# A change to a kernel

A Trainium2 kernel in raw Bass. Each change is traced through the code before it is run; then its result is given, and at the end why.

## The inputs

From the reference program:

~~~python
kernel_name = 'mk_conv_preact_d4_conv_nchw2048_r4_3a6150'
~~~

The reference program's inputs, by name, type and shape:

~~~text
x: float32 [4, 512, 16, 16]
L0_conv_w1: float32 [64, 512]
L0_conv_b1: float32 [64]
L0_conv_w2: float32 [64, 512]
L0_conv_b2: float32 [64]
L0_conv_w3: float32 [512, 512]
L0_conv_b3: float32 [512]
L0_conv_alpha: float32 [1]
L1_conv_conv_w: float32 [512, 512, 1, 9]
L1_conv_conv_b: float32 [512]
L1_conv_prelu_a: float32 []
L2_conv_w1: float32 [64, 512]
L2_conv_b1: float32 [64]
L2_conv_w2: float32 [64, 512]
L2_conv_b2: float32 [64]
L2_conv_w3: float32 [512, 512]
L2_conv_b3: float32 [512]
L2_conv_alpha: float32 [1]
L3_conv_W: float32 [512, 512, 9, 1]
L3_conv_b: float32 [512]
~~~

## The kernel

This version passes the check below. Parts that the changes do not touch are left out, as marked.

~~~python
from contextlib import ExitStack
import concourse.bass as bass
from concourse import mybir
from concourse.alu_op_type import AluOpType as ALU
F32 = mybir.dt.float32
BF16 = mybir.dt.bfloat16
ACT = mybir.ActivationFunctionType
AX_X = mybir.AxisListType.X
P = 128
N = 4
C = 512
K = C // P
T = 16
POS = T * T
PC = POS // P
D = C // 8
G = 32
CG = C // G
COLS = N * T
NC = N * K
EPS = 1e-5
B12_0, B3_0, AL_0, CB_1, PA_1, B12_2, B3_2, AL_2, CB_3, NPAR = 0, 1, 5, 6, 10, 11, 12, 16, 17, 21
SETS = 2
WARM_STATS = [9, 6, 12, 6]
# ... lines 25 to 36 stand in the diff
        self.mean = sem(f"mean_summed{l}")
        self.vadd = sem(f"set_variances_ready{l}")
        self.var = sem(f"var_summed{l}")
        self.gvar = sem(f"gvar_ready{l}")
        self.rstd = sem(f"rstd_ready{l}")
        self.neg = sem(f"mean_negated{l}")
        self.done = sem(f"norm_ready{l}")
class AttentionSems:
    def __init__(self, sem, l):
        self.xn_ready = sem(f"xn_ready{l}")
        self.xnT_mm = sem(f"xnT_mm{l}")
        self.xnT_copied = sem(f"xnT_copied{l}")
        self.e_mm = sem(f"e_mm{l}")
        self.e_ready = sem(f"e_ready{l}")
        self.a_mm = sem(f"a_mm{l}")
        self.r_ready = sem(f"r_ready{l}")
        self.s_mm = sem(f"s_mm{l}")
        self.nmx_ready = sem(f"nmx_ready{l}")
        self.exp_done = sem(f"exp_done{l}")
        self.p_ready = sem(f"p_ready{l}")
        self.pt_mm = sem(f"pt_mm{l}")
        self.pt_copied = sem(f"pt_copied{l}")
        self.o_mm = sem(f"o_mm{l}")
        self.rx_done = sem(f"rx_done{l}")
        self.x_done = sem(f"x_done{l}")
# ... lines 62 to 73 stand in the diff
        self.result = sem(f"last_strip_done{l}")
def preact_stack(nc, a):
    with ExitStack() as ctx:
        def sb(name, shape, dt=F32):
# ... lines 78 to 87 stand in the diff
        gavg = sb("gavg", [P, P])
        w12 = {l: sb(f"w12_{l}", [P, K, 2 * D]) for l in (0, 2)}
        w3 = {l: sb(f"w3_{l}", [P, K, C]) for l in (0, 2)}
        wc = {l: sb(f"wc_{l}", [P, K, C]) for l in (1, 3)}
        xw = sb("xw", [P, T, K, COLS])
        xh = sb("xh", [P, T, K, COLS])
        st = sb("st", [P, NC, SETS, 3])
        svar = sb("svar", [P, NC, SETS])
        dev = sb("dev", [P, NC, SETS])
        dev2 = sb("dev2", [P, NC, SETS])
        vadd = sb("vadd", [P, NC, SETS])
# ... lines 99 to 107 stand in the diff
        xnT = sb("xnT", [P, PC, C])
        e1 = sb("e1", [2 * D, POS])
        e2 = sb("e2", [2 * D, POS])
        prob = sb("prob", [P, PC, POS])
        probT = sb("probT", [P, PC, POS])
        mx = sb("mx", [P, PC])
        nmx = sb("nmx", [P, PC])
        rsum = sb("rsum", [P, PC])
        rrec = sb("rrec", [P, PC])
        rel = sb("rel", [P, K, POS])
# ... lines 118 to 129 stand in the diff
        s_small = sem("small_loaded")
        s_w12 = {l: sem(f"w12_loaded{l}") for l in (0, 2)}
# ... lines 132 to 137 stand in the diff
        att = {l: AttentionSems(sem, l) for l in (0, 2)}
        scan = {l: ScanSems(sem, l) for l in (1, 3)}
        s_dve = sem("vector_chain")
        image_rows = {0: xw, 2: xh}
# ... lines 142 to 148 stand in the diff
            first = K if l in (0, 2) else NC - K
            return [(0, first), (first, NC)]
        def images(engine, image):
            image(0, 0, first=True)
            with engine.Fori(0, (N - 2) // 2) as pair:
                image(pair * 2 + 1, 1)
                image(pair * 2 + 2, 0)
            image(N - 1, 1, last=True)
        def o_bank(m):
            return bank[(4, 4, 5, 6)[m]][:, (0, POS, 0, 0)[m]:(POS, 2 * POS, POS, POS)[m]]
        block = ctx.enter_context(nc.Block())
        @block.sync
        def _(sp):
            sp.dma_start(x0[:, 0, 0:K // 2], a["x"][:, 0, 0:K // 2]).then_inc(s_half[0], 16)
            sp.dma_start(gavg[:], a["gavg"]).then_inc(s_gavg, 16)
            sp.dma_start(par[:], a["par"]).then_inc(s_small, 16)
            sp.dma_start(ident[:], a["ident"]).then_inc(s_small, 16)
            sp.dma_start(w3[0][:], a["w3_0"]).then_inc(s_w3[0], 16)
            for n in range(1, N):
                sp.dma_start(x0[:, n], a["x"][:, n]).then_inc(s_x[n], 16)
            sp.dma_start(wc[1][:], a["wc1"]).then_inc(s_wc[1], 16)
            sp.dma_start(w12[2][:], a["w12_2"]).then_inc(s_w12[2], 16)
            sp.dma_start(w3[2][:], a["w3_2"]).then_inc(s_w3[2], 16)
            sp.dma_start(wc[3][:], a["wc3"]).then_inc(s_wc[3], 16)
            with sp.Fori(0, T - 1) as i:
                t = i * -1 + (T - 1)
# ... lines 175 to 189 stand in the diff
                pe.wait_ge(s.stats, c1)
                if l == 0 and r == 0:
                    pe.wait_ge(s_gavg, 16)
                nc.tensor.matmul(bank[4][:, 0:(c1 - c0) * SETS], gavg[:], st[:, c0:c1, :, 1],
                                 start=True, stop=True).then_inc(s.mean, 1)
            def group_variances(l, r):
                s = norm[l]
                c0, c1 = norm_rounds(l)[r]
                pe.wait_ge(s.vadd, r + 1)
                nc.tensor.matmul(bank[5][:, 0:(c1 - c0) * SETS], gavg[:], vadd[:, c0:c1],
                                 start=True, stop=True).then_inc(s.var, 1)
            def attention(l):
                s = att[l]
                pe.wait_ge(s_w12[l], 16)
                def relu_branch(xn_s, m, done):
                    for k in range(K):
                        mm = nc.tensor.matmul(bank[2 + m // 2][:, m % 2 * POS:(m % 2 + 1) * POS],
                                              w3[l][:, k, m * P:(m + 1) * P], xn_s[:, k],
                                              start=(k == 0), stop=(k == K - 1))
                    if done:
                        mm.then_inc(s.a_mm, 1)
                if l == 0:
                    pe.wait_ge(s_small, 32)
                def image(n, h, first=False, last=False):
                    for k in range(K):
                        pe.wait_ge(s.xn_ready, n * K + k + 1)
                        mm = nc.tensor.matmul(bank[1][:, 0:POS], w12[l][:, k], xn[h][:, k],
                                              start=(k == 0), stop=(k == K - 1))
                    mm.then_inc(s.e_mm, 1)
                    if not first:
                        pe.wait_ge(s.x_done, n * K)
                    for pc in range(PC):
                        for k in range(K):
                            mm = nc.tensor.transpose(bank[6 + pc][:, k * P:(k + 1) * P],
                                                     xn[h][:, k, pc * P:(pc + 1) * P], ident[:])
                        mm.then_inc(s.xnT_mm, 1)
                    if first:
# ... lines 227 to 229 left out
                    for ic in range(PC):
                        rows = slice(ic * D, (ic + 1) * D)
                        mm = nc.tensor.matmul(scores[:, ic * POS:(ic + 1) * POS],
                                              e1[rows, ic * P:(ic + 1) * P], e2[rows], start=True, stop=True)
                    mm.then_inc(s.s_mm, 1)
                    if first:
                        group_means(l, 1)
                    if last:
                        group_means(l + 1, 0)
                    relu_branch(xn[h], 1, True)
                    if first:
                        group_variances(l, 1)
                    if last:
# ... lines 243 to 245 left out
                    for jc in range(PC):
                        for ic in range(PC):
                            mm = nc.tensor.transpose(bank[1 - jc][:, ic * P:(ic + 1) * P],
                                                     prob[:, ic, jc * P:(jc + 1) * P], ident[:])
                        mm.then_inc(s.pt_mm, 1)
                    relu_branch(xn[h], 3, True)
                    pe.wait_ge(s.xnT_copied, (n + 1) * PC)
                    pe.wait_ge(s.pt_copied, (n + 1) * PC)
                    for m in range(K):
                        for jc in range(PC):
                            mm = nc.tensor.matmul(o_bank(m),
                                                  xnT[:, jc, m * P:(m + 1) * P], probT[:, jc],
                                                  start=(jc == 0), stop=(jc == PC - 1))
                        if m:
                            mm.then_inc(s.o_mm, 1)
# ... lines 261 to 291 stand in the diff
                keep_warm(WARM_VARIANCES[l])
            pe.wait_ge(s_zeros, 1)
            for l in range(0, 4, 2):
# ... lines 295 to 301 stand in the diff
            act.dma_start(w12[0][:], a["w12_0"]).then_inc(s_w12[0], 16)
            def attention(l, b12, b3):
                s = att[l]
                def image(n, h, first=False, last=False):
                    act.wait_ge(s.e_mm, n + 1)
                    for rows in (slice(0, D), slice(D, 2 * D)):
                        nc.scalar.activation(e1[rows], bank[1][0:D, 0:POS], ACT.Relu,
                                             bias=par[0:D, b12:b12 + 1]).then_inc(s.e_ready, 1)
                        nc.scalar.activation(e2[rows], bank[1][D:2 * D, 0:POS], ACT.Relu,
                                             bias=par[D:2 * D, b12:b12 + 1]).then_inc(s.e_ready, 1)
                    act.wait_ge(s.xnT_mm, n * PC + 1)
                    nc.scalar.copy(xnT[:, 0], bank[6]).then_inc(s.xnT_copied, 1)
                    act.wait_ge(s.nmx_ready, n + 1)
                    for ic in range(PC):
                        nc.scalar.activation(prob[:, ic], scores[:, ic * POS:(ic + 1) * POS], ACT.Exp,
                                             bias=nmx[:, ic:ic + 1], accum_out=rsum[:, ic:ic + 1])\
                            .then_inc(s.exp_done, 1)
                    def normalise_next():
                        act.wait_ge(norm[l].done, 2)
                        for k in range(K):
                            src, dst = image_in(l, n + 1)[:, k], xn[1 - h][:, k]
                            if l == 2:
                                dst = dst.rearrange("p (t j) -> p t j", t=T)
                            c = (n + 1) * K + k
                            nc.scalar.activation(dst, src, ACT.Identity, bias=nmr[:, bass.ds(c, 1)],
                                                 scale=rstd[:, bass.ds(c, 1)]).then_inc(s.xn_ready, 1)
                    for m in range(K):
                        if m == 0:
# ... lines 330 to 336 stand in the diff
                        nc.scalar.activation(rel[:, m], bank[2 + m // 2][:, m % 2 * POS:(m % 2 + 1) * POS],
                                             ACT.Relu, bias=par[:, b3 + m:b3 + m + 1]).then_inc(s.r_ready, 1)
                    if first:
                        normalise_next()
                    if last:
                        scan_inputs(l + 1, image_rows[l], 0, range(N - 1))
                images(act, image)
            def scan_inputs(l, xr, r, ns):
                act.wait_ge(scan[l].bias, r + 1)
                for n in ns:
                    for k in range(K):
                        c = n * K + k
# ... lines 349 to 359 stand in the diff
        def _(dve):
            chain = [0]
            def link(ins):
                chain[0] += 1
                ins.then_inc(s_dve, 1)
                dve.wait_ge(s_dve, chain[0])
            def column_stats(l, n, k, src):
                nc.vector.bn_stats(st[:, n * K + k].rearrange("p a b -> p (a b)"), src).then_inc(norm[l].stats, 1)
            def image_stats(l, n):
                for k in range(K):
                    if l == 0:
                        if n == 0 and k % (K // 2) == 0:
                            dve.wait_ge(s_half[k // (K // 2)], 16)
                        column_stats(0, n, k, x0[:, n, k])
                    else:
                        column_stats(2, n, k, xw[:, :, k, n * T:(n + 1) * T])
            def set_variances(l, r):
                s = norm[l]
                c0, c1 = norm_rounds(l)[r]
                dve.wait_ge(s.stats, c1)
                nc.vector.tensor_scalar(svar[:, c0:c1], st[:, c0:c1, :, 2], SETS / POS, EPS, ALU.mult, ALU.add)\
                    .then_inc(s_dve, 1)
                chain[0] += 1
                dve.wait_ge(s.mean, r + 1)
                link(nc.vector.reduce_sum(gmean[:, c0:c1], bank[4][:, 0:(c1 - c0) * SETS]
                                          .rearrange("p (c s) -> p c s", s=SETS), AX_X))
                link(nc.vector.tensor_tensor(dev[:, c0:c1], st[:, c0:c1, :, 1],
                                             gmean[:, c0:c1].unsqueeze(2).to_broadcast([P, c1 - c0, SETS]),
# ... lines 388 to 394 stand in the diff
                dve.wait_ge(s.var, r + 1)
                nc.vector.reduce_sum(gvar[:, c0:c1], bank[5][:, 0:(c1 - c0) * SETS]
                                     .rearrange("p (c s) -> p c s", s=SETS), AX_X).then_inc(s.gvar, 1)
            def normalise_first(l):
                dve.wait_ge(norm[l].done, 1)
                for k in range(K):
                    dst = xn[0][:, k]
                    if l == 2:
                        dst = dst.rearrange("p (t j) -> p t j", t=T)
                    nc.vector.tensor_scalar(dst, image_in(l, 0)[:, k], rstd[:, k:k + 1], nmr[:, k:k + 1],
                                            ALU.mult, ALU.add).then_inc(att[l].xn_ready, 1)
            def attention(l, alpha):
                s = att[l]
                def image(n, h, first=False, last=False):
                    dve.wait_ge(s.xnT_mm, n * PC + 2)
                    nc.vector.tensor_copy(xnT[:, 1], bank[7]).then_inc(s.xnT_copied, 1)
                    dve.wait_ge(s.s_mm, n + 1)
                    nc.vector.reduce_max(mx[:], scores.rearrange("p (c j) -> p c j", c=PC), AX_X)\
                        .then_inc(s.chain, 1)
                    dve.wait_ge(s.chain, n * 2 + 1)
                    nc.vector.tensor_scalar(nmx[:], mx[:], -1.0, None, ALU.mult).then_inc(s.nmx_ready, 1)
                    if first:
                        set_variances(l, 1)
                    if last:
                        set_variances(l + 1, 0)
                    dve.wait_ge(s.exp_done, (n + 1) * PC)
                    nc.vector.reciprocal(rrec[:], rsum[:]).then_inc(s.chain, 1)
# ... lines 422 to 428 stand in the diff
                    if last:
                        variances(l + 1, 0)
                    def add_residual(m):
# ... lines 432 to 443 stand in the diff
                        first_states(l + 1, image_rows[l])
                    for i, ms in enumerate(((0, 1), (2,), (3,))):
                        dve.wait_ge(s.o_mm, n * 3 + i + 1)
                        for m in ms:
# ... lines 448 to 454 stand in the diff
                images(dve, image)
            def first_states(l, xr):
                def strip(v):
                    return v[:, :, 0:(N - 1) * T].rearrange("p k (n j) -> p k n j", j=T)
                def wide(v):
                    return v[:, 0:(N - 1) * K].rearrange("p (n k) -> p k n", k=K).unsqueeze(3)\
                        .to_broadcast([P, K, N - 1, T])
                dve.wait_ge(norm[l].done, 1)
# ... lines 463 to 517 stand in the diff
                    for h in range(2):
                        step(i * 2 + 1 + h, i * 2 + 2 + h, 1 - h)
                dve.wait_ge(s.taken, T - 1)
                step(T - 1, T - 2, 1)
                with dve.Fori(0, (T - 4) // 2) as i:
                    last = i * -2 + (T - 3)
                    for h in range(2):
                        step(i * 2 + T + h, last + -h, h)
                step(2 * T - 4, 1, 0)
                step(2 * T - 3, 0, 1)
            def first_image(l):
                def stats(n):
                    if l == 0 and n:
                        dve.wait_ge(s_x[n], 16)
                    image_stats(l, n)
                stats(0)
                set_variances(l, 0)
                variances(l, 0)
                if l == 2:
                    stats(1)
# ... lines 538 to 585 stand in the diff
                pool.wait_ge(s.taken, 1)
                nc.gpsimd.tensor_tensor(inb[:, 0], inb[:, 0], xr[:, 0], ALU.add).then_inc(s.last_in, 1)
                with pool.Fori(0, (T - 2) // 2) as i:
                    for h in range(2):
                        t = i * 2 + 1 + h
                        for u in units:
                            pool.wait_ge(s.state[u], t + 1)
                        nc.gpsimd.tensor_tensor(inb[:, t], state[:, 1 - h], bias, ALU.add).then_inc(s.taken, 1)
                def add_state(j, t, h):
                    for u in units:
                        pool.wait_ge(s.state[u], j + 1)
                    nc.gpsimd.tensor_tensor(xr[:, t], xr[:, t], state[:, h], ALU.add).then_inc(s.taken, 1)
                add_state(T - 1, T - 1, 1)
                with pool.Fori(0, (T - 2) // 2) as i:
                    last = i * -2 + (T - 2)
                    for h in range(2):
# ... lines 602 to 612 stand in the diff
    from concourse.bass_utils import run_bass_kernel_spmd
    def col(v):
        return np.asarray(v).reshape(K, P).T
    def weight(w):
        w = np.asarray(w)
        return np.ascontiguousarray(w.T.reshape(K, P, w.shape[0]).transpose(1, 0, 2))
    def whole(v):
        return np.repeat(np.asarray(v).reshape(1, 1), P, axis=0)
    i = {k: np.asarray(v) for k, v in inputs.items()}
    par = np.concatenate(
        [np.concatenate([i["L0_conv_b1"], i["L0_conv_b2"]])[:, None], col(i["L0_conv_b3"]), whole(i["L0_conv_alpha"]),
         col(i["L1_conv_conv_b"]), whole(i["L1_conv_prelu_a"]),
# ... lines 625 to 627 left out
    arrays = {
        "x": np.ascontiguousarray(i["x"].reshape(N, K, P, T, T).transpose(2, 0, 1, 4, 3)).reshape(P, N, K, POS),
        "par": np.ascontiguousarray(par),
# ... lines 631 to 642 left out
    aps["out"] = nc.dram_tensor("result", (P, T, K, COLS), F32, kind="ExternalOutput").ap()
    preact_stack(nc, aps)
    r = run_bass_kernel_spmd(nc, [{f"in_{k}": v for k, v in arrays.items()}], core_ids=[0])
    out = r.results[0]["result"].reshape(P, T, K, N, T)
    return np.ascontiguousarray(out.transpose(3, 2, 0, 1, 4)).reshape(N, C, T, T)
~~~

## The check

Each version is built for the chip and then run in the instruction-level simulator with its race detector on. The run must end, and the outputs must be finite and agree with the reference within bounds. A version can fail by a data race, a semaphore race, a deadlock, NaN or inf, wrong values, a read of memory that it has not written, or a refusal by the build. The simulator fills memory that was never written with NaN and refuses most reads of bytes that still belong to an earlier tile.

## Change 1, to the kernel above

~~~diff
--- before.py
+++ after.py
@@ -25,12 +25,8 @@
 WARM_MEANS = [3, 3, 3, 3]
 WARM_VARIANCES = [11, 11, 9, 11]
 TILE = 64
-WIDTH = {1: 2, 3: 1}
-ORDER = {
-    1: [(0, 0), (0, 1), (1, 0), (1, 1), (0, 2), (1, 2), (2, 0), (2, 1), (3, 0), (3, 1),
-        (0, 3), (1, 3), (2, 2), (3, 2), (2, 3), (3, 3)],
-    3: [(0, 0), (0, 1), (0, 2), (1, 0), (1, 1), (2, 0), (2, 1), (3, 0), (3, 1),
-        (1, 2), (2, 2), (3, 2), (0, 3), (1, 3), (2, 3), (3, 3)]}
+ORDER = [(0, 0), (0, 1), (0, 2), (1, 0), (1, 1), (2, 0), (2, 1), (3, 0), (3, 1),
+         (1, 2), (2, 2), (3, 2), (0, 3), (1, 3), (2, 3), (3, 3)]
 class NormSems:
     def __init__(self, sem, l):
         self.stats = sem(f"stats_ready{l}")
@@ -62,12 +58,16 @@
         self.chain = sem(f"softmax_chain{l}")
 class ScanSems:
     def __init__(self, sem, l):
-        units = range(K // WIDTH[l])
+        units = range(K)
         self.scaled = sem(f"first_state_scaled{l}")
         self.bias = sem(f"input_bias{l}")
         self.inb = sem(f"inputs_ready{l}")
         self.y = [sem(f"products_done{l}_{u}") for u in units]
-        self.terms = [sem(f"low_lin_ready{l}_{u}") for u in units]
+        self.sloped = [sem(f"sloped_branch_ready{l}_{u}") for u in units]
+        self.summed = [sem(f"first_products_summed{l}_{u}") for u in units]
+        self.cleared = sem(f"banks_cleared{l}")
+        self.seeded = sem(f"inputs_in_banks{l}")
+        self.share = sem(f"input_share_ready{l}")
         self.state = [sem(f"state_ready{l}_{u}") for u in units]
         self.taken = sem(f"state_taken{l}")
         self.last_in = sem(f"last_input{l}")
@@ -78,10 +78,9 @@
             return ctx.enter_context(nc.sbuf_tensor(name, shape, dt))
         def sem(name):
             return ctx.enter_context(nc.semaphore(name))
-        pair01 = ctx.enter_context(nc.psum_tensor("banks01", [P, 2, 512], F32))
-        bank = [pair01[:, b] for b in range(2)] \
-            + [ctx.enter_context(nc.psum_tensor(f"bank{b}", [P, 512], F32))[:] for b in range(2, 8)]
-        scores = pair01.rearrange("p b c -> p (b c)")[:, 512 - POS:512 + POS]
+        banks = ctx.enter_context(nc.psum_tensor("banks", [P, 8, 512], F32))
+        bank = [banks[:, b] for b in range(8)]
+        scores = banks.rearrange("p b c -> p (b c)")[:, 512 - POS:512 + POS]
         x0 = sb("x0", [P, N, K, POS])
         par = sb("par", [P, NPAR])
         ident = sb("ident", [P, P])
@@ -99,9 +98,11 @@
         gmean = sb("gmean", [P, NC])
         gvar = sb("gvar", [P, NC])
         mhalf = sb("mhalf", [P, NC])
-        rstd = sb("rstd", [P, NC])
+        affine = sb("affine", [P, 2, NC])
+        rstd, nmr = affine[:, 0], affine[:, 1]
+        root = sb("root", [P, NC])
+        signed = sb("signed", [P, 2, NC])
         gneg = sb("gneg", [P, NC])
-        nmr = sb("nmr", [P, NC])
         zeros = sb("zeros", [P, 512], BF16)
         warm = sb("warm", [P, 1])
         xn = [sb(f"xn{s}", [P, K, POS]) for s in range(2)]
@@ -118,12 +119,16 @@
         rx = sb("rx", [P, K, POS])
         state = sb("state", [P, 2, K, COLS])
         inb = sb("inb", [P, T, K, COLS])
-        low = sb("low", [P, K, COLS])
-        lin = sb("lin", [P, K, COLS])
+        sloped = sb("sloped", [P, K, COLS])
+        share = sb("share", [P, 2, K, COLS])
         rest = sb("rest", [P, K, COLS])
         negb = sb("negb", [P, K])
         bmr = sb("bmr", [P, NC])
         oma = sb("oma", [P, 1])
+        sign = sb("sign", [P, 1])
+        signal = sb("signal", [P, 1])
+        signb = sb("signb", [P, K])
+        bent = sb("bent", [P, K])
         s_half = [sem(f"first_image_loaded{h}") for h in range(2)]
         s_x = [None] + [sem(f"x_loaded{n}") for n in range(1, N)]
         s_gavg = sem("gavg_loaded")
@@ -132,6 +137,7 @@
         s_w3 = {l: sem(f"w3_loaded{l}") for l in (0, 2)}
         s_wc = {l: sem(f"wc_loaded{l}") for l in (1, 3)}
         s_mhalf = sem("mhalf_set")
+        s_sign = sem("sign_set")
         s_zeros = sem("zeros_set")
         s_out = sem("out_stored")
         norm = [NormSems(sem, l) for l in range(4)]
@@ -142,7 +148,11 @@
         def image_in(l, n):
             if l == 0:
                 return x0[:, n]
-            return xw.rearrange("p w k (n h) -> p n k h w", n=N)[:, n]
+            return xw.rearrange("p w k (n h) -> p n k w h", n=N)[:, n]
+        def by_rows(l, v):
+            return v if l == 0 else v.rearrange("p (h w) -> p w h", w=T)
+        def in_order(l, v):
+            return v if l == 0 else v.rearrange("p (w h) -> p w h", h=T)
         def image_out(l, n):
             return image_rows[l].rearrange("p t k (n j) -> p n k t j", n=N)[:, n]
         def norm_rounds(l):
@@ -175,15 +185,15 @@
                 sp.wait_ge(scan[3].taken, i + T)
                 sp.dma_start(a["out"][:, t], xh[:, t]).then_inc(s_out, 16)
             for p in range(2):
-                sp.wait_ge(scan[3].result, (p + 1) * K // 2 // WIDTH[3])
+                sp.wait_ge(scan[3].result, (p + 1) * K // 2)
                 ks = slice(p * K // 2, (p + 1) * K // 2)
                 sp.dma_start(a["out"][:, 0, ks], xh[:, 0, ks]).then_inc(s_out, 16)
             sp.wait_ge(s_out, 16 * (T - 1 + 2))
         @block.tensor
         def _(pe):
-            def keep_warm(count):
+            def keep_warm(count, b=7):
                 for _ in range(count):
-                    nc.tensor.matmul(bank[7], zeros[:, 0:P], zeros[:], start=True, stop=True)
+                    nc.tensor.matmul(bank[b], zeros[:, 0:P], zeros[:], start=True, stop=True)
             def group_means(l, r):
                 s = norm[l]
                 c0, c1 = norm_rounds(l)[r]
@@ -261,31 +271,43 @@
                         if m == 1:
                             pe.wait_ge(s.r_ready, (n + 1) * K)
                 images(pe, image)
-            def scan_layer(l):
-                s, width = scan[l], WIDTH[l]
-                units = K // width
-                pe.wait_ge(s_wc[l], 16)
-                def step(q, h):
-                    seen = set()
-                    for j, (k, m) in enumerate(ORDER[l]):
-                        u, v = k // width, m // width
-                        first = all(o[1] // width != v for o in ORDER[l][:j])
-                        final = all(o[1] // width != v for o in ORDER[l][j + 1:])
-                        if u not in seen:
-                            pe.wait_ge(s.state[u], q + 1)
-                            seen.add(u)
-                        for c in range(0, P, TILE):
-                            mm = nc.tensor.matmul(
-                                bank[units * h + v][c:c + TILE, (m - v * width) * COLS:(m - v * width + 1) * COLS],
-                                wc[l][:, k, m * P + c:m * P + c + TILE], state[:, h, k],
-                                start=first, stop=final, skip_group_check=True)
-                        if final:
-                            mm.then_inc(s.y[v], 1)
+            def scan_step(l, q, h, seeded):
+                s = scan[l]
+                seen = set()
+                for j, (k, m) in enumerate(ORDER):
+                    first = all(o[1] != m for o in ORDER[:j])
+                    final = all(o[1] != m for o in ORDER[j + 1:])
+                    if seeded and j == 0:
+                        pe.wait_ge(s.seeded, q)
+                    if k not in seen:
+                        pe.wait_ge(s.state[k], q + 1)
+                        seen.add(k)
+                    for c in range(0, P, TILE):
+                        mm = nc.tensor.matmul(
+                            bank[K * h + m][c:c + TILE, 0:COLS], wc[l][:, k, m * P + c:m * P + c + TILE],
+                            state[:, h, k], start=first and not seeded, stop=final, skip_group_check=True)
+                    if final:
+                        mm.then_inc(s.y[m], 1)
+            def clear_banks():
+                pe.wait_ge(norm[1].gvar, 2)
+                for b in range(K, 2 * K):
+                    mm = nc.tensor.matmul(bank[b][:, 0:COLS], zeros[:, 0:P], zeros[:, 0:COLS],
+                                          start=True, stop=True, skip_group_check=True)
+                mm.then_inc(scan[1].cleared, 1)
+            def prelu_scan():
+                pe.wait_ge(s_wc[1], 16)
+                scan_step(1, 0, 0, False)
+                scan_step(1, 1, 1, True)
+                with pe.Fori(0, T - 2) as i:
+                    for h in range(2):
+                        scan_step(1, i * 2 + 2 + h, h, True)
+            def relu_scan():
+                pe.wait_ge(s_wc[3], 16)
                 with pe.Fori(0, T - 1) as i:
                     for h in range(2):
-                        step(i * 2 + h, h)
+                        scan_step(3, i * 2 + h, h, False)
             def critical_norm(l, r):
-                keep_warm(WARM_STATS[l])
+                keep_warm(WARM_STATS[l], 3 if l == 2 else 7)
                 group_means(l, r)
                 keep_warm(WARM_MEANS[l])
                 group_variances(l, r)
@@ -295,7 +317,11 @@
                 critical_norm(l, 0)
                 attention(l)
                 critical_norm(l + 1, 1)
-                scan_layer(l + 1)
+                if l == 0:
+                    clear_banks()
+                    prelu_scan()
+                else:
+                    relu_scan()
         @block.scalar
         def _(act):
             act.dma_start(x0[:, 0, K // 2:], a["x"][:, 0, K // 2:]).then_inc(s_half[1], 16)
@@ -330,7 +356,7 @@
                             act.wait_ge(s.a_mm, n * 2 + 1)
                         if m == 2:
                             act.wait_ge(s.pt_mm, n * PC + 1)
-                            nc.scalar.copy(probT[:, 0], bank[1][:, 0:POS]).then_inc(s.pt_copied, 1)
+                            nc.scalar.copy(by_rows(l, probT[:, 0]), in_order(l, bank[1][:, 0:POS])).then_inc(s.pt_copied, 1)
                             if not last and not first:
                                 normalise_next()
                             act.wait_ge(s.a_mm, n * 2 + 2)
@@ -349,11 +375,41 @@
                         nc.scalar.activation(inb[:, 1:, k, n * T:(n + 1) * T], xr[:, 1:, k, n * T:(n + 1) * T],
                                              ACT.Identity, bias=bmr[:, c:c + 1], scale=rstd[:, c:c + 1])\
                             .then_inc(scan[l].inb, 1)
+            def step_inputs(q, t, h):
+                s = scan[1]
+                if isinstance(q, int) and q == 1:
+                    act.wait_ge(s.cleared, 1)
+                elif not (isinstance(q, int) and q == 0):
+                    for k in range(K):
+                        act.wait_ge(s.state[k], q)
+                if not (isinstance(q, int) and q == 0):
+                    nc.scalar.copy(banks[:, K * h:K * h + K, 0:COLS], inb[:, t]).then_inc(s.seeded, 1)
+                nc.scalar.activation(share[:, h], inb[:, t], ACT.Identity, scale=oma[:, 0:1]).then_inc(s.share, 1)
+            def prelu_inputs():
+                s = scan[1]
+                act.wait_ge(s_sign, 1)
+                act.wait_ge(s.inb, NC)
+                step_inputs(0, 1, 0)
+                step_inputs(1, 2, 1)
+                with act.Fori(0, (T - 4) // 2) as i:
+                    for h in range(2):
+                        step_inputs(i * 2 + 2 + h, i * 2 + 3 + h, h)
+                step_inputs(T - 2, T - 1, 0)
+                act.wait_ge(s.taken, T - 1)
+                step_inputs(T - 1, T - 2, 1)
+                with act.Fori(0, (T - 4) // 2) as i:
+                    last = i * -2 + (T - 3)
+                    for h in range(2):
+                        step_inputs(i * 2 + T + h, last + -h, h)
+                step_inputs(2 * T - 4, 1, 0)
+                act.wait_ge(s.last_in, 1)
+                step_inputs(2 * T - 3, 0, 1)
             act.wait_ge(s_zeros, 1)
             nc.scalar.activation(warm[:], zeros[:, 0:1], ACT.Exp)
             act.wait_ge(s_small, 32)
             attention(0, B12_0, B3_0)
             scan_inputs(1, xw, 1, (N - 1,))
+            prelu_inputs()
             attention(2, B12_2, B3_2)
             scan_inputs(3, xh, 1, (N - 1,))
         @block.vector
@@ -388,7 +444,11 @@
                                              ALU.subtract))
                 link(nc.vector.tensor_tensor(dev2[:, c0:c1], dev[:, c0:c1], dev[:, c0:c1], ALU.mult))
                 nc.vector.tensor_tensor(vadd[:, c0:c1], svar[:, c0:c1], dev2[:, c0:c1], ALU.add).then_inc(s.vadd, 1)
-                nc.vector.tensor_scalar(gneg[:, c0:c1], gmean[:, c0:c1], -1.0, None, ALU.mult).then_inc(s.neg, 1)
+                if l == 2:
+                    nc.vector.tensor_scalar(signed[:, 1, c0:c1], gmean[:, c0:c1], sign[:, 0:1], -1.0, ALU.mult, ALU.mult)\
+                        .then_inc(s.neg, 1)
+                else:
+                    nc.vector.tensor_scalar(gneg[:, c0:c1], gmean[:, c0:c1], -1.0, None, ALU.mult).then_inc(s.neg, 1)
             def variances(l, r):
                 s = norm[l]
                 c0, c1 = norm_rounds(l)[r]
@@ -422,7 +482,7 @@
                     dve.wait_ge(s.chain, n * 2 + 2)
                     for ic in range(PC):
                         nc.vector.tensor_scalar(prob[:, ic], prob[:, ic], rrec[:, ic:ic + 1],
-                                                par[:, alpha:alpha + 1], ALU.mult, ALU.mult)\
+                                                alpha, ALU.mult, ALU.mult)\
                             .then_inc(s.p_ready, 1)
                     if first:
                         variances(l, 1)
@@ -432,12 +492,16 @@
                         dve.wait_ge(s.r_ready, n * K + m + 1)
                         dst, r, x = rx[:, m], rel[:, m], image_in(l, n)[:, m]
                         if l == 2:
-                            dst, r = (v.rearrange("p (t j) -> p t j", t=T) for v in (dst, r))
-                        nc.vector.tensor_tensor(dst, r, x, ALU.add).then_inc(s.rx_done, 1)
+                            dst, r = by_rows(l, dst), r.rearrange("p (w h) -> p w h", h=T)
+                        if l == 2:
+                            nc.vector.scalar_tensor_tensor(dst, x, sign[:, 0:1], r, ALU.mult, ALU.add)\
+                                .then_inc(s.rx_done, 1)
+                        else:
+                            nc.vector.tensor_tensor(dst, r, x, ALU.add).then_inc(s.rx_done, 1)
                     add_residual(0)
                     add_residual(1)
                     dve.wait_ge(s.pt_mm, n * PC + 2)
-                    nc.vector.tensor_copy(probT[:, 1], bank[0][:, 0:POS]).then_inc(s.pt_copied, 1)
+                    nc.vector.tensor_copy(by_rows(l, probT[:, 1]), in_order(l, bank[0][:, 0:POS])).then_inc(s.pt_copied, 1)
                     add_residual(2)
                     add_residual(3)
                     if last:
@@ -448,7 +512,11 @@
                             dve.wait_ge(s.rx_done, n * K + m + 1)
                             o, r = (v.rearrange("p (t j) -> p t j", t=T)
                                     for v in (o_bank(m), rx[:, m]))
-                            nc.vector.tensor_tensor(image_out(l, n)[:, m], o, r, ALU.add).then_inc(s.x_done, 1)
+                            if l == 0:
+                                nc.vector.scalar_tensor_tensor(image_out(l, n)[:, m], r, sign[:, 0:1], o,
+                                                               ALU.mult, ALU.add).then_inc(s.x_done, 1)
+                            else:
+                                nc.vector.tensor_tensor(image_out(l, n)[:, m], o, r, ALU.add).then_inc(s.x_done, 1)
                         for m in ms:
                             dve.wait_ge(s.x_done, n * K + m + 1)
                             column_stats(l + 1, n, m, image_out(l, n)[:, m])
@@ -463,55 +531,69 @@
                 nc.vector.tensor_tensor(strip(rest), strip(xr[:, 0]), wide(rstd), ALU.mult).then_inc(scan[l].scaled, 1)
                 dve.wait_ge(scan[l].scaled, 1)
                 nc.vector.tensor_tensor(strip(state[:, 0]), strip(rest), wide(nmr), ALU.add)
-            def scan_layer(l, xr, cb):
+            def scan_layer(l, xr):
                 s = scan[l]
-                nc.vector.tensor_scalar(negb[:], par[:, cb:cb + K], -1.0, None, ALU.mult).then_inc(s_dve, 1)
-                chain[0] += 1
-                width = WIDTH[l]
-                units = K // width
-                def chunks(u):
-                    return slice(u * width, (u + 1) * width)
+                if l == 3:
+                    nc.vector.tensor_scalar(negb[:], par[:, CB_3:CB_3 + K], -1.0, None, ALU.mult).then_inc(s_dve, 1)
+                    chain[0] += 1
                 dve.wait_ge(norm[l].done, 2)
                 for k in range(K):
                     c = (N - 1) * K + k
                     mm = nc.vector.tensor_scalar(state[:, 0, k, (N - 1) * T:], xr[:, 0, k, (N - 1) * T:],
                                                  rstd[:, c:c + 1], nmr[:, c:c + 1], ALU.mult, ALU.add)
-                    if (k + 1) % width == 0:
-                        mm.then_inc(s.state[k // width], 1)
-                def product(u, h):
-                    return bank[units * h + u][:, 0:width * COLS].rearrange("p (m c) -> p m c", m=width)
+                    mm.then_inc(s.state[k], 1)
+                def product(k, h):
+                    return bank[K * h + k][:, 0:COLS]
                 def is_last(q):
                     return isinstance(q, int) and q == 2 * T - 3
                 def new_state(q, h):
                     return xr[:, 0] if is_last(q) else state[:, 1 - h]
-                def relu_state(q, t, h, u):
-                    dve.wait_ge(s.y[u], q + 1)
-                    nc.vector.scalar_tensor_tensor(new_state(q, h)[:, u], product(u, h)[:, 0], negb[:, u:u + 1],
-                                                   inb[:, t, u], ALU.max, ALU.add)\
-                        .then_inc(s.result if is_last(q) else s.state[u], 1)
-                def prelu_low(q, t, h, u):
-                    dve.wait_ge(s.y[u], q + 1)
-                    nc.vector.tensor_tensor(low[:, chunks(u)], product(u, h),
-                                            negb[:, chunks(u)].unsqueeze(2).to_broadcast([P, width, COLS]),
-                                            ALU.max).then_inc(s.terms[u], 1)
-                def prelu_lin(q, t, h, u):
-                    nc.vector.scalar_tensor_tensor(lin[:, chunks(u)], product(u, h), par[:, PA_1:PA_1 + 1],
-                                                   inb[:, t, chunks(u)], ALU.mult, ALU.add)\
-                        .then_inc(s.terms[u], 1)
-                def prelu_state(q, t, h, u):
-                    dve.wait_ge(s.terms[u], q * 2 + 2)
-                    nc.vector.scalar_tensor_tensor(new_state(q, h)[:, chunks(u)], low[:, chunks(u)], oma[:, 0:1],
-                                                   lin[:, chunks(u)], ALU.mult, ALU.add)\
-                        .then_inc(s.result if is_last(q) else s.state[u], 1)
-                stages = [(stage, u) for u in range(units)
-                          for stage in {1: (prelu_low, prelu_lin, prelu_state), 3: (relu_state,)}[l]]
+                def relu_state(q, t, h, k):
+                    dve.wait_ge(s.y[k], q + 1)
+                    nc.vector.scalar_tensor_tensor(new_state(q, h)[:, k], product(k, h), negb[:, k:k + 1],
+                                                   inb[:, t, k], ALU.max, ALU.add)\
+                        .then_inc(s.result if is_last(q) else s.state[k], 1)
+                def summed(q, k, h):
+                    return rest[:, k] if isinstance(q, int) and q == 0 else product(k, h)
+                def prelu_sum(q, t, h, k):
+                    dve.wait_ge(s.y[k], q + 1)
+                    nc.vector.tensor_tensor(rest[:, k], product(k, h), inb[:, t, k], ALU.add).then_inc(s.summed[k], 1)
+                def prelu_sloped(q, t, h, k):
+                    if isinstance(q, int) and q == 0:
+                        dve.wait_ge(s.summed[k], 1)
+                    else:
+                        dve.wait_ge(s.y[k], q + 1)
+                    nc.vector.scalar_tensor_tensor(sloped[:, k], summed(q, k, h), par[:, PA_1:PA_1 + 1],
+                                                   share[:, h, k], ALU.mult, ALU.add).then_inc(s.sloped[k], 1)
+                def prelu_state(q, t, h, k):
+                    dve.wait_ge(s.sloped[k], q + 1)
+                    nc.vector.scalar_tensor_tensor(new_state(q, h)[:, k], sloped[:, k], bent[:, k:k + 1],
+                                                   summed(q, k, h), ALU.add, ALU.max)\
+                        .then_inc(s.result if is_last(q) else s.state[k], 1)
+                def relu_step(q, t, h):
+                    for k in range(K):
+                        relu_state(q, t, h, k)
+                def prelu_step(q, t, h):
+                    dve.wait_ge(s.share, q + 1)
+                    if isinstance(q, int) and q == 0:
+                        for k in range(K):
+                            prelu_sum(q, t, h, k)
+                    prelu_sloped(q, t, h, 0)
+                    prelu_sloped(q, t, h, 1)
+                    prelu_state(q, t, h, 0)
+                    prelu_state(q, t, h, 1)
+                    for k in range(2, K):
+                        prelu_sloped(q, t, h, k)
+                        prelu_state(q, t, h, k)
                 def step(q, t, h):
                     if not (isinstance(q, int) and q == 0):
                         dve.wait_ge(s.taken, q)
                     if is_last(q):
                         dve.wait_ge(s.last_in, 1)
-                    for stage, u in stages:
-                        stage(q, t, h, u)
+                    if l == 1:
+                        prelu_step(q, t, h)
+                    else:
+                        relu_step(q, t, h)
                 dve.wait_ge(s.inb, NC)
                 step(0, 1, 0)
                 with dve.Fori(0, (T - 2) // 2) as i:
@@ -538,48 +620,70 @@
                 normalise_first(l)
                 for n in range(1 if l == 0 else 2, N):
                     stats(n)
+            def prelu_constants():
+                slope = par[:, PA_1:PA_1 + 1]
+                nc.vector.tensor_scalar(oma[:], slope, -1.0, 1.0, ALU.mult, ALU.add).then_inc(s_dve, 1)
+                nc.vector.tensor_scalar(sign[:], slope, 1.0, 2.0, ALU.is_le, ALU.mult).then_inc(s_dve, 1)
+                chain[0] += 1
+                chain[0] += 1
+                dve.wait_ge(s_dve, chain[0])
+                link(nc.vector.tensor_scalar(sign[:], sign[:], -1.0, None, ALU.add))
+                nc.vector.tensor_scalar(signal[:], par[:, AL_0:AL_0 + 1], sign[:, 0:1], None, ALU.mult)\
+                    .then_inc(s_dve, 1)
+                chain[0] += 1
+                nc.vector.tensor_copy(signed[:, 0], sign[:, 0:1].to_broadcast([P, NC])).then_inc(s_dve, 1)
+                chain[0] += 1
+                link(nc.vector.tensor_scalar(signb[:], par[:, CB_1:CB_1 + K], sign[:, 0:1], None, ALU.mult))
+                nc.vector.tensor_scalar(bent[:], signb[:], oma[:, 0:1], -1.0, ALU.mult, ALU.mult).then_inc(s_sign, 1)
+                dve.wait_ge(s_sign, 1)
             nc.vector.memset(zeros[:], 0.0).then_inc(s_zeros, 1)
             nc.vector.memset(mhalf[:], -0.5).then_inc(s_mhalf, 1)
             first_image(0)
             dve.wait_ge(s_small, 32)
-            nc.vector.tensor_scalar(oma[:], par[:, PA_1:PA_1 + 1], -1.0, 1.0, ALU.mult, ALU.add)\
-                .then_inc(s_mhalf, 1)
-            attention(0, AL_0)
+            prelu_constants()
+            attention(0, signal[:, 0:1])
             set_variances(1, 1)
             variances(1, 1)
-            scan_layer(1, xw, CB_1)
+            scan_layer(1, xw)
             dve.wait_ge(scan[1].taken, 2 * T - 2)
-            dve.wait_ge(scan[1].result, K // WIDTH[1])
+            dve.wait_ge(scan[1].result, K)
             first_image(2)
-            attention(2, AL_2)
+            attention(2, par[:, AL_2:AL_2 + 1])
             set_variances(3, 1)
             variances(3, 1)
-            scan_layer(3, xh, CB_3)
+            scan_layer(3, xh)
         @block.gpsimd
         def _(pool):
+            def layer_bias(l):
+                return signb[:] if l == 1 else par[:, CB_3:CB_3 + K]
             def input_bias(l, r, c0, c1):
-                cb = CB_1 if l == 1 else CB_3
                 pool.wait_ge(norm[l].done, r + 1)
                 nc.gpsimd.tensor_tensor(bmr[:, c0:c1].rearrange("p (n k) -> p n k", k=K),
                                         nmr[:, c0:c1].rearrange("p (n k) -> p n k", k=K),
-                                        par[:, cb:cb + K].unsqueeze(1).to_broadcast([P, (c1 - c0) // K, K]), ALU.add)\
+                                        layer_bias(l).unsqueeze(1).to_broadcast([P, (c1 - c0) // K, K]), ALU.add)\
                     .then_inc(scan[l].bias, 1)
             def inverse_std(l):
                 s = norm[l]
                 for r, (c0, c1) in enumerate(norm_rounds(l)):
                     pool.wait_ge(s.gvar, r + 1)
-                    nc.gpsimd.tensor_tensor(rstd[:, c0:c1], gvar[:, c0:c1], mhalf[:, c0:c1], ALU.pow)\
+                    plain = root if l == 2 else rstd
+                    nc.gpsimd.tensor_tensor(plain[:, c0:c1], gvar[:, c0:c1], mhalf[:, c0:c1], ALU.pow)\
                         .then_inc(s.rstd, 1)
                     pool.wait_ge(s.neg, r + 1)
                     pool.wait_ge(s.rstd, r + 1)
-                    nc.gpsimd.tensor_tensor(nmr[:, c0:c1], gneg[:, c0:c1], rstd[:, c0:c1], ALU.mult)\
-                        .then_inc(s.done, 1)
+                    if l == 2:
+                        nc.gpsimd.tensor_tensor(affine[:, :, c0:c1], signed[:, :, c0:c1],
+                                                root[:, c0:c1].unsqueeze(1).to_broadcast([P, 2, c1 - c0]), ALU.mult)\
+                            .then_inc(s.done, 1)
+                    else:
+                        nc.gpsimd.tensor_tensor(nmr[:, c0:c1], gneg[:, c0:c1], rstd[:, c0:c1], ALU.mult)\
+                            .then_inc(s.done, 1)
                     if l in scan:
                         input_bias(l, r, c0, c1)
-            def scan_layer(l, xr, cb):
+            def scan_layer(l, xr):
                 s = scan[l]
-                units = range(K // WIDTH[l])
-                bias = par[:, cb:cb + K].unsqueeze(2).to_broadcast([P, K, COLS])
+                units = range(K)
+                bias = layer_bias(l).unsqueeze(2).to_broadcast([P, K, COLS])
                 for u in units:
                     pool.wait_ge(s.state[u], 1)
                 nc.gpsimd.tensor_tensor(inb[:, 0], state[:, 0], bias, ALU.add).then_inc(s.taken, 1)
@@ -602,11 +706,12 @@
                         add_state(i * 2 + T + h, last + -h, h)
             pool.wait_ge(s_mhalf, 1)
             inverse_std(0)
+            pool.wait_ge(s_sign, 1)
             inverse_std(1)
-            scan_layer(1, xw, CB_1)
+            scan_layer(1, xw)
             inverse_std(2)
             inverse_std(3)
-            scan_layer(3, xh, CB_3)
+            scan_layer(3, xh)
 def kernel(**inputs):
     import numpy as np
     import concourse.bacc as bacc
~~~

### Trace

1. Hunks in order.
- `WIDTH` goes; one `ORDER` serves both scans.
- `ScanSems` gets 4 units and `sloped`, `summed`, `cleared`, `seeded`, `share`.
- PSUM becomes one tensor `banks` [P,8,512].
- `rstd`, `nmr` become halves of `affine`. `root`, `signed`, `sloped`, `share`, `sign`, `signal`, `signb`, `bent` are new; `low` and `lin` go.
- `image_in` for layer 2 yields w,h; `by_rows` and `in_order` are new.
- PE: `keep_warm` takes a bank; `scan_step`, `clear_banks`, `prelu_scan`, `relu_scan`.
- ACT: reordered probT copy; `prelu_inputs` seeds banks and writes `share`.
- DVE: signed mean, signed residuals, new prelu stages, `prelu_constants`.
- Pool: signed bias, and `affine` written at once for layer 2.

2. Algebra of the prelu. With s=sign, `is_le` then times 2 then minus 1 gives +1 for slope a<=1, else -1. In signed terms y' = max(z', a z') in both cases. `inb` = x'+b', `share` = (1-a)inb. `sloped` = a(p+inb)+share = ap+x'+b'. Adding `bent` = -b'(1-a) gives ap+x'+ab'. The max with p+x'+b' is x'+prelu'(p+b'). The values match.

3. Sign flow. Layer 0 writes `r*sign + o`, with o scaled by `signal` = alpha*sign through prob, so xw holds s·x. Layer 1 normalises s·x with a positive rstd, and its bias is `signb`. Layer 2 needs (x-mean)·root = s(sx)root - s·gmean·root. `signed[:,0]`=s and `signed[:,1]`=-s·gmean, times `root`, give exactly that. The layer 2 residual is `x*sign + r`, unsigned again, and alpha is plain `AL_2`. Layer 3 uses `gneg` and plain `rstd`. Consistent.

4. Layout of layer 2. Does the token order break? xn, e1, e2, xnT, prob and rel are all in (w h). pt banks hold keys on partitions and queries (w h) on the free axis; the copy views source [w,h] and destination "(h w) -> w h", so only queries move to (h w). Keys still match xnT. rx is written through `by_rows` from r and x, both [w,h]. o and rx then agree at `(t j)`, and `image_out` uses t=h. Fine.

5. Constants. oma and the first sign step each add to s_dve, chain +2, then the wait. `link` covers sign. signal, signed and signb add 3, and `link` waits for all of them before `bent`; `s_sign` is waited on by DVE, ACT (before oma) and Pool (before `signb`). Pool's `inverse_std(0)` precedes its s_sign wait and needs only gvar from attention 0, while DVE reaches `prelu_constants` before that attention: no cycle. `s_mhalf` now stops at 1, and its printed waiter asks for 1.

6. Loop counts, T=16. PE: q=0, 1, then 14 trips of two, q=2..29. ACT: q=0 (t=1), 1 (t=2), 2..13 (t=3..14), 14 (t=15), 15 (t=14), 16..27 (t=13..2), 28 (t=1), 29 (t=0). DVE has the same t. `seeded` reaches q at step q, and PE waits q. `share` reaches q+1, and DVE waits q+1.

7. Seeded accumulation: are the written bits set? Banks 0-3: q=0 uses start on both 64-column tiles for columns 0:64, setting bits. Banks 4-7: `clear_banks` writes zeros with start on the same columns. The Trainium skill's PSUM page says ScalarE writes neither set nor clear bits and that a matmul without `first_mm` adds where the bit is set. So q>=1 adds onto the seed. No later start touches those columns before the scan ends.

8. When does ACT write a bank group? State starts at 1 and step j leaves j+2. ACT at q waits `state[k]` >= q for all four, so step q-2 is done: q=2 waits 2, step 0 over; q=16 waits 16, step 14 over; q=29 waits 29, step 27 over. DVE's reads of that half and of `share[:, h]` are finished, and PE's step q-1 works in the other half. PE's first matmul waits for the seed. No bank is shared in time. For q=1 `cleared` stands in.

9. `clear_banks` on banks 4-7: bank 5's reader incremented `gvar` to 2, and bank 4's reader was linked before it. Bank 6/7 copies were waited by `xnT_copied`; the o reads precede the stats that group_means(1,1) awaits. Closed. Banks 0-3 at q=0: relu reads were waited by `r_ready`, pt reads by `pt_copied`.

10. Pool overwrites `inb[:, t]` for t=1..14 after state >= t+1, step t-1 done. That step's ACT reads of `inb[:, t]` come before: q=0 through DVE's share wait, later q through share and through PE's seeded wait. In the second half ACT waits `taken` >= T-1, which includes the write at t=14, and `last_in` before t=0. Pool gets there with step 13 done, which does not depend on that ACT wait. No deadlock.

11. `keep_warm` on bank 3 before norm 2: PE has waited `state[3]` >= 30, thus step 28's DVE read of bank 3 is over, and step 29 reads banks 4-7. Would bank 4 be hit? group_means(2,0) waits stats that DVE produces only after `result` >= 4. The warm matmuls on bank 7 follow it.

12. DVE internals: q=0 writes `rest`, waits `summed`, then reads; its older reader in `first_states` precedes the state increments that lead to y. `sloped` is waited at q+1 before use, and its overwrite one step later follows y[k] >= q+2, which needs all states. The single PSUM operand rule holds in each new instruction: sloped, bent, product; r, sign, o.

13. `affine` for layer 2: written after gvar of that round, long after layer 1's readers. `root` is waited through `rstd`, `signed[:,1]` through `neg`. `relu_scan` in layer 3: PE at q waits state[0] >= q+1, step q-1 begun, so step q-2's reads are over. Output waits 2 and 4 match k order. Space grows by about 1.5 KiB against large slack; semaphores stay below the 256 on the core, of which some are reserved.

14. Weighing. No fault found. The riskiest access is ACT's four-bank seed write, closed by `act.wait_ge(s.state[k], q)` and `pe.wait_ge(s.seeded, q)`; some risk remains in the builder's view of a multi-bank write. The forecast is a pass.

Verdict before the run: it passes the check (chance of passing: 84 in 100).

### Result

The version passed the check.

## Why change 1 passed

A near version failed with a data race:

~~~text
PsumBankConflict: PSUM bank conflict (core 0): DVE READ(banks) and the earlier PE WRITE(banks) both use PSUM bank 7, partitions 0-31, and nothing orders them: the earlier instruction is PE instruction #1195 and engine DVE is only synchronized with PE instructions through #1183.
Prior Instruction I-549 :  PE Matmult out=[dt.float32@banks_set+3584:[[4096, 128], [1, 512]]] in=[dt.bfloat16@zeros_set:[[512, 128], [1, 512]], dt.bfloat16@zeros_set:[[512, 128], [1, 128]]] start_tensor_calc=True stop_tensor_calc=True tile_size=(128, 128) tile_position=(0, 0) 
[cut]
~~~

From that version to this one:

~~~diff
--- before.py
+++ after.py
@@ -192,7 +192,7 @@
         @block.tensor
         def _(pe):
-            def keep_warm(count):
+            def keep_warm(count, b=7):
                 for _ in range(count):
-                    nc.tensor.matmul(bank[7], zeros[:, 0:P], zeros[:], start=True, stop=True)
+                    nc.tensor.matmul(bank[b], zeros[:, 0:P], zeros[:], start=True, stop=True)
             def group_means(l, r):
                 s = norm[l]
@@ -308,5 +308,5 @@
                         scan_step(3, i * 2 + h, h, False)
             def critical_norm(l, r):
-                keep_warm(WARM_STATS[l])
+                keep_warm(WARM_STATS[l], 3 if l == 2 else 7)
                 group_means(l, r)
                 keep_warm(WARM_MEANS[l])
~~~

Step q = 29 of layer 1's scan puts its products in banks 4 to 7, since `bank[K * h + m]` has h = 1. DVE reads bank 7 last, through `product(3, 1)`. PE issues these matmuls and goes straight on to `critical_norm(2, 0)`, with no wait in between. `keep_warm(WARM_STATS[l])` then runs 12 matmuls before `group_means` waits on `s.stats`.

The line that keeps this right is `keep_warm(WARM_STATS[l], 3 if l == 2 else 7)`. Bank 3 belongs to h = 0 and was last read in step 28. That read's instruction raised `state[3]` to 30, and PE waited for 30 in step 29.

The near version lacks the argument and still writes `bank[7]`. Its message names DVE READ(banks) against PE #1195, a 512-column matmul on `zeros` in bank 7, with DVE synchronized only through #1183. The gap of 12 matches `WARM_STATS[2]`. The pair is likely the final `prelu_sloped` or `prelu_state` read at k = 3; the DVE instruction itself is cut.

The later warm matmuls may use bank 7: they follow the stats wait, and DVE starts `first_image(2)` only after `dve.wait_ge(scan[1].result, K)`.

The deciding rule is in the message and in the Trainium skill's PSUM page: two engines' accesses to one bank and quadrant must be ordered.

On a chip. No chip run of this version is shown, and a pass in the simulator leaves that open.

The trace in hindsight. Step 11 decided it: bank 3's last reader is step 28, behind `state[3]` at 30, while bank 7 is still in use by step 29. The last step instead ranked ACT's four-bank seed write as riskiest; its doubt about the builder's view of that write is settled by the pass.

Step 5 is false in "needs only gvar from attention 0": round 0's `gvar` comes from `variances(l, 0)` in `first_image(0)`, and `s.neg` is waited on too. The no-cycle result stands.

Step 13 is false in "about 1.5 KiB": `share` 2048 and `sloped` 1024, less 2048 for `low` and `lin`, plus `root` 64, `signed` 128 and 40 for the small tiles gives 1256 bytes, about 1.2 KiB.

To carry over. When a scan's products come to fill every PSUM bank, check each filler matmul issued right after its last step: its target bank's last reader must be behind a wait that PE has already passed.
